# A change to a kernel

A Trainium2 kernel in raw Bass. Each change is traced through the code before it is run; then its result is given, and at the end why.

## The inputs

The reference program's inputs, by name, type and shape:

~~~text
x: float32 [2, 128, 256]
ctx_1024: float32 [2, 2048, 128]
mask_BxS2_bf1: bool [2, 2048]
L0_xattn_Wq: float32 [256, 2048]
L0_xattn_Wk: float32 [128, 1024]
L0_xattn_Wv: float32 [128, 1024]
L0_xattn_Wo: float32 [2048, 256]
L0_attn_w_qkv: float32 [256, 768]
L0_attn_w_out: float32 [256, 256]
L0_attn_q_gain: float32 [16]
L0_ffn_router_weight: float32 [8, 256]
L0_ffn_router_bias: float32 [8]
L0_ffn_gate_up_proj: float32 [8, 256, 512]
L0_ffn_gate_up_proj_bias: float32 [8, 512]
L0_ffn_down_proj: float32 [8, 256, 256]
L0_ffn_down_proj_bias: float32 [8, 256]
~~~

## The kernel

This version passes the check below. Parts that the changes do not touch are left out, as marked.

~~~python
import concourse.bass as bass
from concourse import mybir
from contextlib import ExitStack
import math
def perceiver_block(nc, x, ctx, mask, Wq, Wk, Wv, Wo, w_qkv, w_out, q_gain, router_w, router_b,
                    gate_up, gate_up_bias, down, down_bias, rope, out):
    f32, f32r, bf16, u8 = mybir.dt.float32, mybir.dt.float32r, mybir.dt.bfloat16, mybir.dt.uint8
    ALU, ACT, AX = mybir.AluOpType, mybir.ActivationFunctionType, mybir.AxisListType
    P = 128
    B, T, D = x.shape
    KEYS, DV = ctx.shape[1], ctx.shape[2]
    DC = D // P
    H = Wq.shape[1] // P
    G = Wk.shape[1] // P
    KB = KEYS // P
    PAIRS = B * G
    SH = 16
    SD = D // SH
    E, TWO_I = gate_up.shape[0], gate_up.shape[2]
    IC = TWO_I // 2 // P
    SCALE = 1.0 / math.sqrt(P)
    MASKED = 3.0e38
    CAUSAL = -3.0e38
    LN_EPS, UNIT_EPS = 1e-5, 1e-6
    ALPHA, LIMIT = 1.702, 7.0
    es = ExitStack()
    with es:
        at = {"next": (nc.sbuf_base + 63) // 64 * 64}
        def size(dt):
            return {f32: 4, f32r: 4, bf16: 2, u8: 1}[dt]
        def sb(name, shape, dt, over=None):
            n = size(dt)
            for s in shape[1:]:
                n *= s
            n = (n + 31) // 32 * 32
            if over is None:
                offset = at["next"]
                at["next"] += n
            else:
                offset = over["next"]
                over["next"] += n
                assert over["next"] <= over["end"], name
            return nc.alloc_sbuf_tensor_at(name, shape, dt, offset=offset)
        def region(nbytes):
            start = at["next"]
            at["next"] += nbytes
            return lambda skip=0: {"next": start + skip, "end": start + nbytes}
        def sem(name):
            return es.enter_context(nc.semaphore(name))
# ... lines 50 to 54 left out
        att_acc = sb("att_acc", [P, B, 2, D], f32)
        w_qkv_s = sb("w_qkv_s", [P, DC, 3 * D], f32)
        w_out_s = sb("w_out_s", [P, DC, D], f32)
        gain_b = sb("gain_b", [P, SH], f32)
        rope_s = sb("rope_s", [P, 2, SD], f32)
        router_wT = sb("router_wT", [P, DC, E], f32)
        router_bb = sb("router_bb", [P, E], f32)
        gu_biasT = sb("gu_biasT", [P, IC, 2, E], f32)
        down_b = sb("down_b", [E, D], f32)
        causal = sb("causal", [P, P], f32)
        lower = sb("lower", [P, E, E], f32)
        minus_half = sb("minus_half", [P, 2 * SH], f32)
        ln_st = sb("ln_st", [P, 3, B, 6], f32)
        ln_mv = sb("ln_mv", [P, 3, B, 2], f32)
        ln_ve = sb("ln_ve", [P, 3, B], f32)
        ln_rs = sb("ln_rs", [P, 3, B], f32)
        row_max = sb("row_max", [P, 2, 8], f32)
        neg_max = sb("neg_max", [P, 2, 2], f32)
        row_sum = sb("row_sum", [P, 2, 4], f32)
        head_sum = sb("head_sum", [P, 2, 2], f32)
        head_inv = sb("head_inv", [P, 2, 2], f32)
        q_pair = sb("q_pair", [P, 2 * P], f32)
        u_s = sb("u_s", [P, 2 * P], f32)
# ... lines 78 to 118 left out
        EA, DA = 3, 2
# ... lines 120 to 132 left out
        part = KB * P * 4
        def per_row(name, shape, dt, piece, skip):
            out_ = []
            for b in range(B):
                o = r_ctx((2 * piece + b) * part + skip)
                out_.append(sb(f"{name}{b}", [P] + shape, dt, o))
                assert o["next"] <= r_ctx()["next"] + (2 * piece + b + 1) * part, name
            return out_
# ... lines 141 to 143 left out
        h1 = per_row("h1", [D], f32, 0, 7168)
        sq = per_row("sq", [2 * D], f32, 1, 0)
        res = per_row("res", [D], f32, 1, 0)
        hT1 = per_row("hT1", [DC * P], f32, 1, 2048)
# ... lines 148 to 151 left out
        yT = per_row("yT", [DC * P], f32, 1, 7168)
        sm1 = per_row("sm1", [SH, P], f32, 2, 0)
        p1T = per_row("p1T", [2, 4, P], f32, 3, 0)
        x1 = per_row("x1", [D], f32, 3, 4096)
        x2 = per_row("x2", [D], f32, 3, 5120)
        hT2 = per_row("hT2", [DC, T], f32, 3, 6144)
# ... lines 158 to 160 left out
        norm_s = per_row("norm_s", [4, 2 * SH], f32, 0, 7168)
# ... lines 162 to 164 left out
        gap = per_row("gap", [4], f32, 1, 1088)
        rank = per_row("rank", [E], f32, 1, 1120)
# ... lines 167 to 169 left out
        ps = es.enter_context(nc.psum_tensor("ps", [P, 8 * 512], f32))
        def bank(k, n=512):
            return ps[:, 512 * k:512 * k + n]
# ... lines 173 to 185 left out
        u_ready, u_copied, proj_ready, proj_added = sem("u_ready"), sem("u_copied"), sem("proj_ready"), sem("proj_added")
        sums_ready, inv_ready = sem("sums_ready"), sem("inv_ready")
# ... lines 188 to 192 left out
        def engines_of(task):
            kind, n = task
            if kind == "ctx":
                return ("act", "dve")
            if kind == "wp":
                return ("act",) if n % 2 else ("dve",)
            return ("act",) if kind in on_act else ("dve",)
        def evacuated(task):
            e = engines_of(task)[-1]
            upto = prep[:prep.index(task) + 1]
            return (prep_act if e == "act" else prep_dve), sum(e in engines_of(t) for t in upto)
        n_act = sum("act" in engines_of(t) for t in prep)
        n_dve = sum("dve" in engines_of(t) for t in prep)
        def pair_loop(eng, body):
            body(0, 0)
            body(1, 1)
            with eng.Fori(1, G // 2) as two:
                body(two * 2, 2)
                body(two * 2 + 1, 3)
            for m in range(G, PAIRS + 2):
                body(m, m)
        def wait_above(eng, s, value, at_value):
            if at_value > 0:
                eng.wait_ge(s, value)
        def live(p):
            return 0 <= p < PAIRS
        def norm_count(n, b):
            return b if n == 0 else B + 2 * b + n - 1
        def norm_stats(dve, n, b, src):
            k = norm_count(n, b)
            dve.bn_stats(ln_st[:, n, b, :], src).then_inc(ln_stat, 1)
            dve.wait_ge(ln_stat, k + 1)
            dve.bn_aggr(ln_mv[:, n, b, :], ln_st[:, n, b, :]).then_inc(ln_aggr, 1)
            dve.wait_ge(ln_aggr, k + 1)
            dve.tensor_scalar(ln_ve[:, n, b:b + 1], ln_mv[:, n, b, 1:2], LN_EPS, None, ALU.add).then_inc(ln_var, 1)
        def norm_root(pool, n, b):
            k = norm_count(n, b)
            pool.wait_ge(ln_var, k + 1)
            pool.tensor_tensor(ln_rs[:, n, b:b + 1], ln_ve[:, n, b:b + 1], minus_half[:, 0:1], ALU.pow).then_inc(ln_rstd, 1)
        def norm_apply(dve, n, b, src, dst):
            k = norm_count(n, b)
            dve.wait_ge(ln_rstd, k + 1)
            dve.tensor_scalar(dst, src, ln_mv[:, n, b, 0:1], ln_rs[:, n, b:b + 1], ALU.subtract, ALU.mult).then_inc(ln_out, 1)
        s_ = {name: sem(name) for name in (
            "qkz_clear", "norm_sums", "norm_inv", "up_min", "up_ready", "qk_pe", "squares", "self_nb",
            "self_exp", "self_pT", "self_y", "pT_act", "gap", "gap_exp", "gate_min", "tanh_ready",
            "res_added", "att_sum", "x1_ready", "norm_a", "norm_gain", "normed", "rotated", "qk_final",
            "self_scores", "self_max", "pT_dve", "self_inv", "y_ready", "self_proj", "x2_ready",
            "router_ready", "lg", "top", "cmp", "before", "above", "ranked", "gap_one", "second", "gap_inv",
            "both", "gates_ready", "gatesT", "gatesT_copied", "bias_ready", "res_init", "gu_pe", "glu",
            "down_ready", "act_ready", "hT1_pe", "hT1_ready", "v_pe", "v_ready", "qkTa_ready", "qkTb_ready",
            "yT_pe", "yT_ready", "hT2_pe", "hT2_ready", "qkTa_pe", "qkTb_pe",)}.__getitem__
        A_BANK, B_BANK = 2, 3
        def run_steps(eng, step, steps):
            for name, n in steps:
                step(eng, name, n)
        SELF = ["x1", "h1", "hT1", "qk", "v", "gain", "unit", "rope", "qkTa", "qkTb", "S0", "S1", "S2", "S3",
                "T0", "T1", "Y0", "T2", "Y1", "T3", "Y2", "Y3", "y", "yT", "proj", "h2", "hT2", "router", "rank", "weigh",
                "gT", "bias"]
        SELF_0 = [(name, 0) for name in SELF]
        BESIDE = {}
        for n, step in enumerate(SELF_0):
            BESIDE[G + 2 + n // 8, n % 8] = [step]
        TAIL = [(name, 1) if isinstance(name, str) else ("expert", name) for name in (
            "x1", "h1", 0, "hT1", "qk", 1, "v", "gain", "unit", "rope", 2, "qkTa", "qkTb", "S0", 3, "S1", "S2", "S3", 4,
            "T0", "T1", "Y0", "T2", 5, "Y1", "T3", "Y2", "Y3", 6, "y", "yT", 7, "proj", "h2", "hT2", "router", 8, "rank",
            "weigh", "gT", 9, "bias", 10, 11, 12, 13, 14, 15, 16, 17)]
        def pool_step(pool, name, b):
            if name == "x1":
                pool.wait_ge(proj_added, G * (b + 1))
                pool.memset(qkz[b][:, :, :], 0.0).then_inc(s_("qkz_clear"), 1)
                norm_root(pool, 1, b)
            elif name == "qk":
                pool.wait_ge(s_("norm_sums"), b + 1)
                pool.tensor_tensor(norm_s[b][:, 2, :], norm_s[b][:, 1, :], minus_half[:, :], ALU.pow).then_inc(s_("norm_inv"), 1)
            elif name == "proj":
                norm_root(pool, 2, b)
            elif name == "expert" and b < B * E:
                pool.wait_ge(s_("up_min"), b + 1)
                pool.tensor_scalar(up_1[:, b % 2, :], up_c[:, b % 2, :], -LIMIT, 1.0, ALU.max, ALU.add).then_inc(s_("up_ready"), 1)
        def act_step(act, name, b):
            def copy_out(wait_for, dst, src, done):
                act.wait_ge(s_(wait_for), b + 1)
                act.activation(dst, src, ACT.Copy).then_inc(s_(done), 1)
            if name == "hT1":
                copy_out("hT1_pe", hT1[b][:, :], bank(A_BANK, DC * P), "hT1_ready")
            elif name == "qk":
                act.wait_ge(s_("qk_pe"), b + 1)
                act.activation(sq[b][:, :], bank(B_BANK), ACT.Square).then_inc(s_("squares"), 1)
            elif name == "v":
                copy_out("v_pe", v1[b][:, :], bank(A_BANK, D), "v_ready")
# ... lines 284 to 287 left out
            elif name[0] == "S":
                g = int(name[1])
                act.wait_ge(s_("self_nb"), 4 * b + g + 1)
                for n in range(4 * g, 4 * g + 4):
                    last = act.activation(sm1[b][:, n, :], sm1[b][:, n, :], ACT.Exp, bias=stat_s[:, b, 1, n:n + 1],
                                          accum_out=stat_s[:, b, 2, n:n + 1])
                last.then_inc(s_("self_exp"), 1)
            elif name in ("T0", "T2"):
                g = int(name[1])
                act.wait_ge(s_("self_pT"), 4 * b + g + 1)
                if g == 2:
                    act.wait_ge(s_("self_y"), 4 * b + 1)
                act.activation(p1T[b][:, 0, :, :], bank(A_BANK), ACT.Copy).then_inc(s_("pT_act"), 1)
            elif name == "yT":
                copy_out("yT_pe", yT[b][:, :], bank(A_BANK, DC * P), "yT_ready")
            elif name == "hT2":
                copy_out("hT2_pe", hT2[b][:, :, :], bank(A_BANK, DC * P), "hT2_ready")
            elif name == "rank":
                act.wait_ge(s_("gap"), b + 1)
                act.activation(gap[b][:, 1:2], gap[b][:, 0:1], ACT.Exp).then_inc(s_("gap_exp"), 1)
            elif name == "expert" and b < B * E:
                act.wait_ge(s_("gate_min"), b + 1)
                act.activation(tanh_s[:, b % 2, :], gate_s[:, b % 2, :], ACT.Tanh, scale=ALPHA / 2).then_inc(s_("tanh_ready"), 1)
            elif name == "expert" and b == B * E:
                store(act, 0)
        def store(act, b=B - 1):
            act.wait_ge(s_("res_added"), E * (b + 1))
            act.dma_start(out[b], res[b][:, :]).then_inc(out_stored, 16)
            if b == B - 1:
                act.wait_ge(out_stored, 16 * B)
        def dve_step(dve, name, b):
            if name == "x1":
                dve.wait_ge(proj_added, G * (b + 1))
                dve.tensor_tensor(y1[b][:, :], att_acc[:, b, 0, :], att_acc[:, b, 1, :], ALU.add).then_inc(s_("att_sum"), 1)
                dve.wait_ge(s_("att_sum"), b + 1)
                dve.scalar_tensor_tensor(out=x1[b][:, :], in0=y1[b][:, :], scalar=attend[:, b:b + 1], in1=xt[:, b, :],
                                         op0=ALU.mult, op1=ALU.add).then_inc(s_("x1_ready"), 1)
                dve.wait_ge(s_("x1_ready"), b + 1)
                norm_stats(dve, 1, b, x1[b][:, :])
            elif name == "h1":
                norm_apply(dve, 1, b, x1[b][:, :], h1[b][:, :])
            elif name == "qk":
                dve.wait_ge(s_("squares"), b + 1)
                dve.tensor_reduce(norm_s[b][:, 0, :], sq[b][:, :].rearrange("p (h d) -> p h d", d=SD), AX.X, ALU.add).then_inc(s_("norm_a"), 1)
                dve.wait_ge(s_("norm_a"), b + 1)
                dve.tensor_scalar(norm_s[b][:, 1, :], norm_s[b][:, 0, :], UNIT_EPS, None, ALU.add).then_inc(s_("norm_sums"), 1)
            elif name == "unit":
                dve.wait_ge(s_("norm_inv"), b + 1)
                dve.wait_ge(small_in, 16 * 6)
                dve.tensor_tensor(norm_s[b][:, 3, 0:SH], norm_s[b][:, 2, 0:SH], gain_b[:, :], ALU.mult)
                dve.tensor_copy(norm_s[b][:, 3, SH:2 * SH], norm_s[b][:, 2, SH:2 * SH]).then_inc(s_("norm_gain"), 1)
                dve.wait_ge(s_("norm_gain"), b + 1)
                dve.wait_ge(s_("qkz_clear"), b + 1)
                qk_v = bank(B_BANK).rearrange("p (w n two d) -> p w n two d", w=2, two=2, d=SD)
                rg_v = norm_s[b][:, 3, :].rearrange("p (w n two) -> p w n two", w=2, two=2)
                for w in range(2):
                    dve.tensor_tensor(even[b][:, w], qk_v[:, w, :, 0, :], rg_v[:, w, :, 0:1].broadcast_to([P, SH // 2, SD]), ALU.mult)
                    dst = qkz[b][:, 1 + w, :].rearrange("p (n two d) -> p n two d", two=2, d=SD)
                    last = dve.tensor_tensor(dst[:, :, 1, :], qk_v[:, w, :, 1, :], rg_v[:, w, :, 1:2].broadcast_to([P, SH // 2, SD]), ALU.mult)
                last.then_inc(s_("normed"), 1)
            elif name == "rope":
                dve.wait_ge(s_("normed"), b + 1)
                ev = even[b][:, :, :, :].rearrange("p w n d -> p (w n) d")
                ra = rot_a[b][:, :, :, :].rearrange("p w n d -> p (w n) d")
                rb = rot_b[b][:, :, :, :].rearrange("p w n d -> p (w n) d")
                HD = SD // 2
                dve.tensor_tensor(ra, ev, rope_s[:, 0:1, :].broadcast_to([P, SH, SD]), ALU.mult)
                dve.tensor_tensor(rb[:, :, 0:HD], ev[:, :, HD:SD], rope_s[:, 1:2, 0:HD].broadcast_to([P, SH, HD]), ALU.mult)
                dve.tensor_tensor(rb[:, :, HD:SD], ev[:, :, 0:HD], rope_s[:, 1:2, HD:SD].broadcast_to([P, SH, HD]), ALU.mult)\
                    .then_inc(s_("rotated"), 1)
                dve.wait_ge(s_("rotated"), b + 1)
                for w in range(2):
                    dst = qkz[b][:, 2 * w, :].rearrange("p (n two d) -> p n two d", two=2, d=SD)
                    last = dve.tensor_tensor(dst[:, :, 0, :], rot_a[b][:, w], rot_b[b][:, w], ALU.add)
                last.then_inc(s_("qk_final"), 1)
            elif name[0] == "S":
                g = int(name[1])
                dve.wait_ge(consts_ready, 2)
                dve.wait_ge(s_("self_scores"), 4 * b + g + 1)
                for r in range(4):
                    n = 4 * g + r
                    last = dve.tensor_tensor_reduce(sm1[b][:, n, :], bank(A_BANK + g % 2)[:, r * P:(r + 1) * P], causal[:, :],
                                                    1.0, CAUSAL, ALU.add, ALU.max, stat_s[:, b, 0, n:n + 1])
                last.then_inc(s_("self_max"), 1)
                dve.wait_ge(s_("self_max"), 4 * b + g + 1)
                dve.tensor_scalar(stat_s[:, b, 1, 4 * g:4 * g + 4], stat_s[:, b, 0, 4 * g:4 * g + 4], -1.0, None, ALU.mult)\
# ... lines 374 to 380 left out
            elif name == "y":
# ... lines 382 to 388 left out
                for c in range(2):
                    for r in range(2):
                        last = dve.tensor_tensor(o_v[:, c, :, r, :], y_v[:, c, :, r, :],
                                                 l_v[:, c, :, r:r + 1].broadcast_to([P, 4, SD]), ALU.mult)
                last.then_inc(s_("y_ready"), 1)
            elif name == "proj":
                dve.wait_ge(s_("self_proj"), b + 1)
                dve.tensor_tensor(x2[b][:, :], x1[b][:, :], bank(B_BANK, D), ALU.add).then_inc(s_("x2_ready"), 1)
                dve.wait_ge(s_("x2_ready"), b + 1)
                norm_stats(dve, 2, b, x2[b][:, :])
            elif name == "h2":
                norm_apply(dve, 2, b, x2[b][:, :], h1[b][:, :])
            elif name == "router":
                dve.wait_ge(s_("router_ready"), b + 1)
                dve.tensor_tensor(lg[b][:, :], bank(B_BANK, E), router_bb[:, :], ALU.add).then_inc(s_("lg"), 1)
                dve.wait_ge(s_("lg"), b + 1)
                dve.max(top[b][:, :], lg[b][:, :]).then_inc(s_("top"), 1)
# ... lines 406 to 409 left out
                dve.wait_ge(s_("top"), b + 1)
                dve.tensor_tensor(gap[b][:, 0:1], top[b][:, 1:2], top[b][:, 0:1], ALU.subtract).then_inc(s_("gap"), 1)
            elif name == "rank":
                dve.wait_ge(s_("cmp"), b + 1)
                dve.tensor_tensor(cmp_b[b][:, :, :], cmp_b[b][:, :, :], lower[:, :, :], ALU.mult).then_inc(s_("before"), 1)
                dve.wait_ge(s_("before"), b + 1)
                dve.tensor_tensor(cmp_a[b][:, :, :], cmp_a[b][:, :, :], cmp_b[b][:, :, :], ALU.add).then_inc(s_("above"), 1)
                dve.wait_ge(s_("above"), b + 1)
                dve.tensor_reduce(rank[b][:, :], cmp_a[b][:, :, :], AX.X, ALU.add).then_inc(s_("ranked"), 1)
            elif name == "weigh":
                dve.wait_ge(s_("gap_exp"), b + 1)
                dve.tensor_scalar(gap[b][:, 2:3], gap[b][:, 1:2], 1.0, None, ALU.add).then_inc(s_("gap_one"), 1)
                dve.wait_ge(s_("ranked"), b + 1)
                dve.tensor_scalar(pick[b][:, 0, :], rank[b][:, :], 1.0, gap[b][:, 1:2], ALU.is_equal, ALU.mult).then_inc(s_("second"), 1)
                dve.wait_ge(s_("gap_one"), b + 1)
                dve.reciprocal(gap[b][:, 3:4], gap[b][:, 2:3]).then_inc(s_("gap_inv"), 1)
                dve.wait_ge(s_("second"), b + 1)
                dve.scalar_tensor_tensor(out=pick[b][:, 1, :], in0=rank[b][:, :], scalar=0.0, in1=pick[b][:, 0, :],
                                         op0=ALU.is_equal, op1=ALU.add).then_inc(s_("both"), 1)
                dve.wait_ge(s_("gap_inv"), b + 1)
                dve.wait_ge(s_("both"), b + 1)
                dve.tensor_scalar(gates[b][:, 0, :], pick[b][:, 1, :], gap[b][:, 3:4], None, ALU.mult)
                dve.tensor_scalar(gates[b][:, 1, :], pick[b][:, 1, :], gap[b][:, 3:4], 0.5, ALU.mult, ALU.mult).then_inc(s_("gates_ready"), 1)
            elif name == "gT":
                dve.wait_ge(s_("gatesT"), b + 1)
# ... lines 435 to 470 left out
        def pe_step(pe, name, b):
# ... lines 472 to 558 left out
            elif name == "expert":
# ... lines 560 to 578 left out
                if n >= 2:
# ... lines 580 to 584 left out
                    if o >= 2:
                        pe.wait_ge(s_("res_added"), o - 1)
                    w = down_a[:, e] if e < DA else down_b_[:, e - DA]
                    for ic in range(IC):
# ... lines 589 to 593 left out
        def _(sp):
# ... lines 595 to 597 left out
            for b in range(B):
                if b == 0:
                    sp.dma_start(ctx_s[:, 0:KB, :], ctx_v[:, 0]).then_inc(ctx_in[0], 16)
                    for i in range(4):
                        w = H * P // 4
                        sp.dma_start(wq_s[:, :, i * w:(i + 1) * w],
                                     Wq.rearrange("(c p) n -> p c n", p=P)[:, :, i * w:(i + 1) * w]).then_inc(wq_in[i], 16)
                else:
                    sp.dma_start(ctx_s[:, KB:2 * KB, :], ctx_v[:, 1]).then_inc(ctx_in[1], 16)
            sp.dma_start(wv_s[:, :], Wv).then_inc(wv_in, 16)
            sp.dma_start(wo_s[:, :, :], Wo.rearrange("(h p) n -> p h n", p=P)).then_inc(wo_in, 16)
# ... lines 609 to 626 left out
        def _(pool):
            pool.memset(ident[:, :], 0.0).then_inc(pool_set, 1)
            pool.memset(minus_half[:, :], -0.5).then_inc(pool_set, 1)
            pool.memset(causal[:, :], 0.0).then_inc(pool_set, 1)
            pool.memset(lower[:, :, :], 1.0).then_inc(pool_set, 1)
# ... lines 632 to 640 left out
            def split_ctx(j):
                part = slice(4 * j, 4 * j + 4)
                pool.wait_ge(ctx_rounded, j + 1)
                pool.tensor_tensor(ctx_lo[:, part, :], ctx_s[:, part, :], ctx_hi[:, part, :].bitcast(f32), ALU.subtract)\
                    .then_inc(ctx_split, 1)
            def split_q(m, par, m_at):
                if m_at >= 2:
                    pool.wait_ge(scores_ready, 8 * (m - 1))
                wait_above(pool, q_split_ready, m, m_at)
                src = qp[:, bass.ds(m * (2 * P), 2 * P)]
                pool.tensor_copy(q_pair[:, :], src)
                pool.tensor_copy(qs_hi[:, par, :], src).then_inc(q_hi_ready, 1)
                pool.wait_ge(q_hi_ready, m + 1)
                pool.tensor_tensor(qs_lo[:, par, :], q_pair[:, :], qs_hi[:, par, :].bitcast(f32), ALU.subtract)\
                    .then_inc(q_split_ready, 1)
# ... lines 656 to 658 left out
            pool.wait_ge(s, v)
            split_q(0, 0, 0)
            split_q(1, 1, 1)
            with pool.Fori(1, G // 2) as two:
                split_q(two * 2, 0, 2)
                split_q(two * 2 + 1, 1, 3)
            for m in range(G, PAIRS):
                split_q(m, m % 2, m)
                if m == G + 3:
                    run_steps(pool, pool_step, [("x1", 0), ("qk", 0)])
                if m == G + 5:
                    run_steps(pool, pool_step, [("proj", 0)])
            run_steps(pool, pool_step, TAIL)
        @block.tensor
        def _(pe):
            pe.wait_ge(ident_ready, 1)
            for k, task in enumerate(prep):
                kind, n = task
                if k >= 8:
                    s, v = evacuated(prep[k - 8])
                    pe.wait_ge(s, v)
                bk = bank(k % 8)
                if kind in ("wkT", "wvT"):
                    pe.wait_ge(wk_in if kind == "wkT" else wv_in, 16)
                    src = wk_s if kind == "wkT" else wv_s
                    for i in range(4):
# ... lines 685 to 733 left out
            def body(m, a):
                par = a % 2
                for i in range(8):
                    if live(a):
                        b, h = a // G, i // 4
                        if i == 0:
                            pe.wait_ge(q_split_ready, m + 1)
                        wait_above(pe, scores_drained, 8 * m + i - 1, 8 * a + i - 1)
                        dst = bank(i % 2)
                        keys = slice((i % 4) * 512, (i % 4 + 1) * 512)
                        qh, ql = qs_hi[:, par, h * P:(h + 1) * P], qs_lo[:, par, h * P:(h + 1) * P]
                        pe.matmul(dst, qh, ctxT_hi[:, b, keys], start=True, stop=False)
                        pe.matmul(dst, qh, ctxT_lo[:, b, keys], start=False, stop=False)
                        mm = pe.matmul(dst, ql, ctxT_hi[:, b, keys], start=False, stop=True)
                        mm.then_inc(scores_ready, 1)
                    d = 1 if i >= 2 else 2
                    t = (i - 2) % 8
                    if live(a - d) or live(a - (1 if i >= 4 else 2)):
                        wait_above(pe, lo_ready, 8 * m + i - 11, 8 * a + i - 11)
                    if live(a - d):
                        if t % 4 == 0:
                            pe.wait_ge(exps, 4 * (m - d) + 3 + t // 4)
                        for j in range(4):
                            kb, h = 2 * t + j // 2, j % 2
                            mm = pe.transpose(bank(4 + t % 2)[:, j * P:(j + 1) * P],
                                              probs[:, (a - d) % 2, h, kb * P:(kb + 1) * P], ident[:, :])
                        mm.then_inc(pT_ready, 1)
                    d = 1 if i >= 4 else 2
                    t = (i - 4) % 8
                    if live(a - d):
                        b = (a - d) // G
                        if t == 0:
                            wait_above(pe, u_copied, m - d, a - d)
                        for j in range(2):
                            kb = 2 * t + j
                            hi, lo = pT_hi[:, t % 4, j * 2 * P:(j + 1) * 2 * P], pT_lo[:, t % 4, j * 2 * P:(j + 1) * 2 * P]
                            ch, cl = ctx_hi[:, b * KB + kb, :], ctx_lo[:, b * KB + kb, :]
                            pe.matmul(bank(6, 2 * P), ch, hi, start=(kb == 0), stop=False)
                            pe.matmul(bank(6, 2 * P), ch, lo, start=False, stop=False)
                            mm = pe.matmul(bank(6, 2 * P), cl, hi, start=False, stop=(kb == KB - 1))
                        if t == 7:
                            mm.then_inc(u_ready, 1)
                    if i == 6 and live(a - 2):
                        b = (a - 2) // G
                        pe.wait_ge(u_copied, m - 1)
                        wait_above(pe, proj_added, m - 2, a - 2)
                        for h in range(2):
                            w = wprime_v[:, bass.ds((m - 2 - G * b) * (2 * D) + h * D, D)]
                            mm = pe.matmul(bank(7)[:, h * D:(h + 1) * D], u_s[:, h * P:(h + 1) * P], w, start=True, stop=True)
                        mm.then_inc(proj_ready, 1)
                    run_steps(pe, pe_step, BESIDE.get((m, i), ()) if isinstance(m, int) else ())
            wprime_v = wprime[:, :, :].rearrange("p h n -> p (h n)")
            pair_loop(pe, body)
            run_steps(pe, pe_step, TAIL)
        @block.scalar
        def _(act):
            act.dma_start(mask_u8[:, :, :].rearrange("p b n -> p (b n)"), mask.rearrange("b n -> (b n)").partition_broadcast(P)).then_inc(mask_in, 16)
            act.dma_start(gu_bias[:, :], gate_up_bias).then_inc(small_in, 16)
            act.dma_start(router_s[:, :], router_w).then_inc(small_in, 16)
            act.dma_start(router_bb[:, :], router_b.partition_broadcast(P)).then_inc(small_in, 16)
            act.dma_start(gain_b[:, :], q_gain.partition_broadcast(P)).then_inc(small_in, 16)
            act.dma_start(rope_s[:, :, :], rope).then_inc(small_in, 16)
            act.dma_start(down_b[:, :], down_bias).then_inc(small_in, 16)
            for k, task in enumerate(prep):
# ... lines 798 to 800 left out
                if kind == "ctx":
                    if n % 4 == 0:
                        act.wait_ge(ctx_in[n // 4], 16)
                    act.activation(ctx_hi[:, 4 * n:4 * n + 4, :], ctx_s[:, 4 * n:4 * n + 4, :], ACT.Copy).then_inc(ctx_rounded, 1)
                act.wait_ge(prep_pe, k + 1)
                bk = bank(k % 8)
# ... lines 807 to 811 left out
                    o_ = qT[:, n % 2, :]
                elif kind == "wvT":
                    o_ = wvT[:, 4 * n:4 * n + 4, :].rearrange("p g c -> p (g c)")
                elif kind == "wp":
                    o_ = wprime[:, 2 * n:2 * n + 2, :].rearrange("p g c -> p (g c)")
                act.activation(o_, bk, ACT.Copy).then_inc(prep_act, 1)
            act.wait_ge(ctx_split, 8)
            def body(m, a):
                for i in range(8):
                    if i == 4 and live(a - 2):
                        act.wait_ge(u_ready, m - 1)
                        act.activation(u_s[:, :], bank(6, 2 * P), ACT.Copy).then_inc(u_copied, 1)
                    d = 1 if i >= 2 else 2
                    t = (i - 2) % 8
                    if live(a - d):
                        act.wait_ge(pT_ready, 8 * m + i - 9)
                        act.activation(pT_hi[:, t % 4, :], bank(4 + t % 2), ACT.Copy).then_inc(hi_ready, 1)
                    if i % 2 == 1:
                        d, h, half = (0, 0, (i - 5) // 2) if i >= 5 else (1, 1, (i - 1) // 2)
                        if live(a - d):
                            par, c = (a - d) % 2, 2 * h + half
                            act.wait_ge(nb_ready, 2 * (m - d) + h + 1)
                            act.activation(probs[:, par, h, half * 1024:(half + 1) * 1024],
                                           scores[:, h, half * 1024:(half + 1) * 1024], ACT.Exp,
                                           bias=neg_max[:, par, h:h + 1], scale=SCALE,
                                           accum_out=row_sum[:, par, c:c + 1]).then_inc(exps, 1)
                    run_steps(act, act_step, BESIDE.get((m, i), ()) if isinstance(m, int) else ())
            pair_loop(act, body)
            run_steps(act, act_step, TAIL)
            store(act)
        @block.vector
        def _(dve):
            dve.memset(att_acc[:, :, :, :], 0.0).then_inc(acc_clear, 1)
            dve.wait_ge(x_in, 16)
            for b in range(B):
                norm_stats(dve, 0, b, xt[:, b, :])
            for b in range(B):
                norm_apply(dve, 0, b, xt[:, b, :], h0[:, b, :])
            for k, task in enumerate(prep):
# ... lines 851 to 854 left out
                if kind == "ctx":
# ... lines 856 to 860 left out
                    if n == 3:
                        dve.wait_ge(mask_in, 16)
                        dve.tensor_scalar(mask_bias[:, :, :], mask_u8[:, :, :], 1.0, MASKED, ALU.subtract, ALU.mult).then_inc(mask_ready, 1)
                        dve.tensor_reduce(attend[:, :], mask_u8[:, :, :], AX.X, ALU.max).then_inc(mask_ready, 1)
                    continue
# ... lines 866 to 874 left out
                elif kind == "qp":
                    for b in range(B):
                        last = dve.tensor_copy(qp[:, (b * G + n) * 2 * P:(b * G + n + 1) * 2 * P].rearrange("p (h t) -> p h t", h=2),
                                               bk.rearrange("p (h b t) -> p h b t", h=2, b=B)[:, :, b, :])
                    last.then_inc(prep_dve, 1)
                    continue
                elif kind == "wp":
                    o_ = wprime[:, 2 * n:2 * n + 2, :].rearrange("p g c -> p (g c)")
                dve.tensor_copy(o_, bk).then_inc(prep_dve, 1)
            dve.wait_ge(ctx_split, 8)
            dve.wait_ge(mask_ready, 2)
            dve.wait_ge(acc_clear, 2)
            def body(m, a):
                for i in range(8):
                    d = 1 if i >= 2 else 2
                    t = (i - 2) % 8
                    if live(a):
                        dve.wait_ge(scores_ready, 8 * m + i + 1)
                        wait_above(dve, exps, 4 * m + i // 2 - 3, 4 * a + i // 2 - 3)
                        wait_above(dve, scores_drained, 8 * m + i, 8 * a + i)
                    if live(a - d):
                        dve.wait_ge(hi_ready, 8 * m + i - 9)
                        dve.tensor_tensor(pT_lo[:, t % 4, :], bank(4 + t % 2), pT_hi[:, t % 4, :].bitcast(f32),
                                          ALU.subtract).then_inc(lo_ready, 1)
                    if live(a):
                        b, h, par = a // G, i // 4, a % 2
                        keys = slice((i % 4) * 512, (i % 4 + 1) * 512)
                        dve.tensor_tensor_reduce(scores[:, h, keys], bank(i % 2), mask_bias[:, b, keys], 1.0,
                                                 row_max[:, par, i - 1:i] if i % 4 else -MASKED,
                                                 ALU.add, ALU.max, row_max[:, par, i:i + 1]).then_inc(scores_drained, 1)
                        if i % 4 == 3:
                            dve.wait_ge(scores_drained, 8 * m + i + 1)
                            dve.tensor_scalar(neg_max[:, par, h:h + 1], row_max[:, par, i:i + 1], -SCALE, None,
                                              ALU.mult).then_inc(nb_ready, 1)
                    if i == 6 and live(a - 1):
                        par = (a - 1) % 2
                        dve.wait_ge(exps, 4 * m)
                        dve.tensor_reduce(head_sum[:, par, :], row_sum[:, par, :].rearrange("p (h two) -> p h two", two=2),
                                          AX.X, ALU.add).then_inc(sums_ready, 1)
                        dve.wait_ge(sums_ready, m)
                        dve.reciprocal(head_inv[:, par, :], head_sum[:, par, :]).then_inc(inv_ready, 1)
                    if i == 7 and live(a - 2):
                        b, par = (a - 2) // G, a % 2
                        dve.wait_ge(proj_ready, m - 1)
                        wait_above(dve, proj_added, m - 2, a - 2)
                        dve.wait_ge(inv_ready, m - 1)
                        for h in range(2):
                            last = dve.scalar_tensor_tensor(out=att_acc[:, b, h, :], in0=bank(7)[:, h * D:(h + 1) * D],
                                                            scalar=head_inv[:, par, h:h + 1], in1=att_acc[:, b, h, :],
                                                            op0=ALU.mult, op1=ALU.add)
                        last.then_inc(proj_added, 1)
                    run_steps(dve, dve_step, BESIDE.get((m, i), ()) if isinstance(m, int) else ())
            pair_loop(dve, body)
            run_steps(dve, dve_step, TAIL)
_INS = ['x', 'ctx_1024', 'mask_BxS2_bf1', 'L0_xattn_Wq', 'L0_xattn_Wk', 'L0_xattn_Wv', 'L0_xattn_Wo', 'L0_attn_w_qkv',
        'L0_attn_w_out', 'L0_attn_q_gain', 'L0_ffn_router_weight', 'L0_ffn_router_bias', 'L0_ffn_gate_up_proj',
        'L0_ffn_gate_up_proj_bias', 'L0_ffn_down_proj', 'L0_ffn_down_proj_bias']
_OUTS = [((2, 128, 256), 'float32')]
def _rope_table(tokens=128, width=16, base=10000.0):
    import numpy as _np
    half = width // 2
    freq = _np.float32(base) ** (-_np.arange(half, dtype=_np.float32) / _np.float32(half))
    theta = _np.arange(tokens, dtype=_np.float32)[:, None] * freq[None, :]
    c, s = _np.cos(theta), _np.sin(theta)
    return _np.stack([_np.concatenate([c, c], 1), _np.concatenate([-s, s], 1)], 1).astype(_np.float32)
def kernel(**inputs):
# ... lines 941 to 946 left out
    for name in _INS + ['rope']:
# ... lines 948 to 951 left out
        args.append(nc.dram_tensor(f"in_{name}_dram", a.shape, _mybir.dt.from_np(a.dtype), kind="ExternalInput").ap())
    for i, (shape, dtype) in enumerate(_OUTS):
        dt = _mybir.dt.from_np(_np.dtype(dtype))
        args.append(nc.dram_tensor(f"out_{i}_dram", shape, dt, kind="ExternalOutput").ap())
# ... lines 956 to 960 left out
~~~

## The check

Each version is built for the chip and then run in the instruction-level simulator with its race detector on. The run must end, and the outputs must be finite and agree with the reference within bounds. A version can fail by a data race, a semaphore race, a deadlock, NaN or inf, wrong values, a read of memory that it has not written, or a refusal by the build. The simulator fills memory that was never written with NaN and refuses most reads of bytes that still belong to an earlier tile.

## Change 1, to the kernel above

~~~diff
--- before.py
+++ after.py
@@ -4,7 +4,7 @@
 import math
 def perceiver_block(nc, x, ctx, mask, Wq, Wk, Wv, Wo, w_qkv, w_out, q_gain, router_w, router_b,
                     gate_up, gate_up_bias, down, down_bias, rope, out):
-    f32, f32r, bf16, u8 = mybir.dt.float32, mybir.dt.float32r, mybir.dt.bfloat16, mybir.dt.uint8
+    f32, i32, f32r, bf16, u8 = mybir.dt.float32, mybir.dt.int32, mybir.dt.float32r, mybir.dt.bfloat16, mybir.dt.uint8
     ALU, ACT, AX = mybir.AluOpType, mybir.ActivationFunctionType, mybir.AxisListType
     P = 128
     B, T, D = x.shape
@@ -22,6 +22,7 @@
     MASKED = 3.0e38
     CAUSAL = -3.0e38
     LN_EPS, UNIT_EPS = 1e-5, 1e-6
+    ROOT_BITS = float(0x5F3759DF)
     ALPHA, LIMIT = 1.702, 7.0
     es = ExitStack()
     with es:
@@ -63,7 +64,7 @@
         down_b = sb("down_b", [E, D], f32)
         causal = sb("causal", [P, P], f32)
         lower = sb("lower", [P, E, E], f32)
-        minus_half = sb("minus_half", [P, 2 * SH], f32)
+        minus_half = sb("minus_half", [P, 1], f32)
         ln_st = sb("ln_st", [P, 3, B, 6], f32)
         ln_mv = sb("ln_mv", [P, 3, B, 2], f32)
         ln_ve = sb("ln_ve", [P, 3, B], f32)
@@ -234,9 +235,9 @@
             dve.wait_ge(ln_rstd, k + 1)
             dve.tensor_scalar(dst, src, ln_mv[:, n, b, 0:1], ln_rs[:, n, b:b + 1], ALU.subtract, ALU.mult).then_inc(ln_out, 1)
         s_ = {name: sem(name) for name in (
-            "qkz_clear", "norm_sums", "norm_inv", "up_min", "up_ready", "qk_pe", "squares", "self_nb",
-            "self_exp", "self_pT", "self_y", "pT_act", "gap", "gap_exp", "gate_min", "tanh_ready",
-            "res_added", "att_sum", "x1_ready", "norm_a", "norm_gain", "normed", "rotated", "qk_final",
+            "qkz_clear", "up_min", "up_ready", "qk_pe", "squares", "self_nb", "self_exp", "self_pT",
+            "self_y", "pT_act", "gap", "gap_exp", "gate_min", "tanh_ready", "res_added", "root_y", "root_u",
+            "att_sum", "x1_ready", "norm_a", "norm_sums", "norm_gain", "normed", "rotated", "qk_final",
             "self_scores", "self_max", "pT_dve", "self_inv", "y_ready", "self_proj", "x2_ready",
             "router_ready", "lg", "top", "cmp", "before", "above", "ranked", "gap_one", "second", "gap_inv",
             "both", "gates_ready", "gatesT", "gatesT_copied", "bias_ready", "res_init", "gu_pe", "glu",
@@ -246,15 +247,22 @@
         def run_steps(eng, step, steps):
             for name, n in steps:
                 step(eng, name, n)
-        SELF = ["x1", "h1", "hT1", "qk", "v", "gain", "unit", "rope", "qkTa", "qkTb", "S0", "S1", "S2", "S3",
-                "T0", "T1", "Y0", "T2", "Y1", "T3", "Y2", "Y3", "y", "yT", "proj", "h2", "hT2", "router", "rank", "weigh",
-                "gT", "bias"]
-        SELF_0 = [(name, 0) for name in SELF]
-        BESIDE = {}
-        for n, step in enumerate(SELF_0):
-            BESIDE[G + 2 + n // 8, n % 8] = [step]
+        SELF_0 = [
+            ("x1", "dve", 0), ("h1", "dve", 1), ("hT1", "pe", 2), ("hT1", "act", 3), ("qk", "pe", 4), ("qk", "act", 5),
+            ("v", "pe", 5), ("v", "act", 6), ("qk", "dve", 7), ("inv1", "dve", 8), ("inv2", "dve", 9), ("unit", "dve", 10),
+            ("rope", "dve", 11), ("qkTa", "pe", 12), ("qkTa", "act", 13), ("qkTb", "pe", 13), ("qkTb", "act", 14),
+            ("S0", "pe", 15), ("S0", "dve", 16), ("S0", "act", 17), ("S1", "pe", 17), ("S1", "dve", 18), ("S1", "act", 19),
+            ("S2", "pe", 19), ("S2", "dve", 20), ("S2", "act", 21), ("S3", "pe", 21), ("S3", "dve", 22), ("S3", "act", 23),
+            ("T0", "pe", 23), ("T0", "act", 24), ("T1", "pe", 25), ("Y0", "pe", 26), ("T1", "dve", 26), ("T2", "pe", 27),
+            ("Y1", "pe", 28), ("T2", "act", 28), ("T3", "pe", 29), ("Y2", "pe", 30), ("T3", "dve", 30), ("Y3", "pe", 31),
+            ("y", "dve", 32), ("yT", "pe", 33), ("yT", "act", 34), ("proj", "pe", 35), ("proj", "dve", 36), ("h2", "dve", 38),
+            ("hT2", "pe", 39), ("hT2", "act", 40), ("router", "pe", 41), ("router", "dve", 42), ("rank", "act", 43),
+            ("rank", "dve", 43), ("weigh", "dve", 44), ("gT", "pe", 45), ("gT", "dve", 46), ("bias", "pe", 47), ("bias", "dve", 48)]
+        def beside(eng, m, i):
+            return [(name, 0) for name, e, slot in SELF_0 if e == eng and m == G + 2 + slot // 8 and i == slot % 8] \
+                if isinstance(m, int) else []
         TAIL = [(name, 1) if isinstance(name, str) else ("expert", name) for name in (
-            "x1", "h1", 0, "hT1", "qk", 1, "v", "gain", "unit", "rope", 2, "qkTa", "qkTb", "S0", 3, "S1", "S2", "S3", 4,
+            "x1", "h1", 0, "hT1", "qk", 1, "v", "inv1", "inv2", "unit", "rope", 2, "qkTa", "qkTb", "S0", 3, "S1", "S2", "S3", 4,
             "T0", "T1", "Y0", "T2", 5, "Y1", "T3", "Y2", "Y3", 6, "y", "yT", 7, "proj", "h2", "hT2", "router", 8, "rank",
             "weigh", "gT", 9, "bias", 10, 11, 12, 13, 14, 15, 16, 17)]
         def pool_step(pool, name, b):
@@ -262,9 +270,6 @@
                 pool.wait_ge(proj_added, G * (b + 1))
                 pool.memset(qkz[b][:, :, :], 0.0).then_inc(s_("qkz_clear"), 1)
                 norm_root(pool, 1, b)
-            elif name == "qk":
-                pool.wait_ge(s_("norm_sums"), b + 1)
-                pool.tensor_tensor(norm_s[b][:, 2, :], norm_s[b][:, 1, :], minus_half[:, :], ALU.pow).then_inc(s_("norm_inv"), 1)
             elif name == "proj":
                 norm_root(pool, 2, b)
             elif name == "expert" and b < B * E:
@@ -315,6 +320,14 @@
             act.dma_start(out[b], res[b][:, :]).then_inc(out_stored, 16)
             if b == B - 1:
                 act.wait_ge(out_stored, 16 * B)
+        def newton(dve, b, k):
+            y, s, u = norm_s[b][:, 2, :], norm_s[b][:, 1, :], norm_s[b][:, 0, :]
+            dve.wait_ge(s_("root_y"), 4 * b + k + 1)
+            dve.scalar_tensor_tensor(out=u, in0=y, scalar=-0.5, in1=y, op0=ALU.mult, op1=ALU.mult).then_inc(s_("root_u"), 1)
+            dve.wait_ge(s_("root_u"), 6 * b + 2 * k + 1)
+            dve.tensor_tensor(u, u, s, ALU.mult).then_inc(s_("root_u"), 1)
+            dve.wait_ge(s_("root_u"), 6 * b + 2 * k + 2)
+            dve.scalar_tensor_tensor(out=y, in0=u, scalar=1.5, in1=y, op0=ALU.add, op1=ALU.mult).then_inc(s_("root_y"), 1)
         def dve_step(dve, name, b):
             if name == "x1":
                 dve.wait_ge(proj_added, G * (b + 1))
@@ -331,8 +344,14 @@
                 dve.tensor_reduce(norm_s[b][:, 0, :], sq[b][:, :].rearrange("p (h d) -> p h d", d=SD), AX.X, ALU.add).then_inc(s_("norm_a"), 1)
                 dve.wait_ge(s_("norm_a"), b + 1)
                 dve.tensor_scalar(norm_s[b][:, 1, :], norm_s[b][:, 0, :], UNIT_EPS, None, ALU.add).then_inc(s_("norm_sums"), 1)
+                dve.wait_ge(s_("norm_sums"), b + 1)
+                dve.tensor_scalar(norm_s[b][:, 2, :].bitcast(i32), norm_s[b][:, 1, :].bitcast(i32), -0.5, ROOT_BITS,
+                                  ALU.mult, ALU.add).then_inc(s_("root_y"), 1)
+                newton(dve, b, 0)
+            elif name in ("inv1", "inv2"):
+                newton(dve, b, int(name[3]))
             elif name == "unit":
-                dve.wait_ge(s_("norm_inv"), b + 1)
+                dve.wait_ge(s_("root_y"), 4 * (b + 1))
                 dve.wait_ge(small_in, 16 * 6)
                 dve.tensor_tensor(norm_s[b][:, 3, 0:SH], norm_s[b][:, 2, 0:SH], gain_b[:, :], ALU.mult)
                 dve.tensor_copy(norm_s[b][:, 3, SH:2 * SH], norm_s[b][:, 2, SH:2 * SH]).then_inc(s_("norm_gain"), 1)
@@ -665,7 +684,7 @@
             for m in range(G, PAIRS):
                 split_q(m, m % 2, m)
                 if m == G + 3:
-                    run_steps(pool, pool_step, [("x1", 0), ("qk", 0)])
+                    run_steps(pool, pool_step, [("x1", 0)])
                 if m == G + 5:
                     run_steps(pool, pool_step, [("proj", 0)])
             run_steps(pool, pool_step, TAIL)
@@ -762,26 +781,24 @@
                     t = (i - 4) % 8
                     if live(a - d):
                         b = (a - d) // G
-                        if t == 0:
-                            wait_above(pe, u_copied, m - d, a - d)
+                        u_bank = bank(6 + (a - d) % 2, 2 * P)
                         for j in range(2):
                             kb = 2 * t + j
                             hi, lo = pT_hi[:, t % 4, j * 2 * P:(j + 1) * 2 * P], pT_lo[:, t % 4, j * 2 * P:(j + 1) * 2 * P]
                             ch, cl = ctx_hi[:, b * KB + kb, :], ctx_lo[:, b * KB + kb, :]
-                            pe.matmul(bank(6, 2 * P), ch, hi, start=(kb == 0), stop=False)
-                            pe.matmul(bank(6, 2 * P), ch, lo, start=False, stop=False)
-                            mm = pe.matmul(bank(6, 2 * P), cl, hi, start=False, stop=(kb == KB - 1))
+                            pe.matmul(u_bank, ch, hi, start=(kb == 0), stop=False)
+                            pe.matmul(u_bank, ch, lo, start=False, stop=False)
+                            mm = pe.matmul(u_bank, cl, hi, start=False, stop=(kb == KB - 1))
                         if t == 7:
                             mm.then_inc(u_ready, 1)
                     if i == 6 and live(a - 2):
                         b = (a - 2) // G
                         pe.wait_ge(u_copied, m - 1)
-                        wait_above(pe, proj_added, m - 2, a - 2)
                         for h in range(2):
                             w = wprime_v[:, bass.ds((m - 2 - G * b) * (2 * D) + h * D, D)]
-                            mm = pe.matmul(bank(7)[:, h * D:(h + 1) * D], u_s[:, h * P:(h + 1) * P], w, start=True, stop=True)
+                            mm = pe.matmul(bank(6 + a % 2)[:, h * D:(h + 1) * D], u_s[:, h * P:(h + 1) * P], w, start=True, stop=True)
                         mm.then_inc(proj_ready, 1)
-                    run_steps(pe, pe_step, BESIDE.get((m, i), ()) if isinstance(m, int) else ())
+                    run_steps(pe, pe_step, beside('pe', m, i))
             wprime_v = wprime[:, :, :].rearrange("p h n -> p (h n)")
             pair_loop(pe, body)
             run_steps(pe, pe_step, TAIL)
@@ -818,14 +835,14 @@
             act.wait_ge(ctx_split, 8)
             def body(m, a):
                 for i in range(8):
-                    if i == 4 and live(a - 2):
-                        act.wait_ge(u_ready, m - 1)
-                        act.activation(u_s[:, :], bank(6, 2 * P), ACT.Copy).then_inc(u_copied, 1)
                     d = 1 if i >= 2 else 2
                     t = (i - 2) % 8
                     if live(a - d):
                         act.wait_ge(pT_ready, 8 * m + i - 9)
                         act.activation(pT_hi[:, t % 4, :], bank(4 + t % 2), ACT.Copy).then_inc(hi_ready, 1)
+                    if i == 4 and live(a - 2):
+                        act.wait_ge(u_ready, m - 1)
+                        act.activation(u_s[:, :], bank(6 + a % 2, 2 * P), ACT.Copy).then_inc(u_copied, 1)
                     if i % 2 == 1:
                         d, h, half = (0, 0, (i - 5) // 2) if i >= 5 else (1, 1, (i - 1) // 2)
                         if live(a - d):
@@ -835,7 +852,7 @@
                                            scores[:, h, half * 1024:(half + 1) * 1024], ACT.Exp,
                                            bias=neg_max[:, par, h:h + 1], scale=SCALE,
                                            accum_out=row_sum[:, par, c:c + 1]).then_inc(exps, 1)
-                    run_steps(act, act_step, BESIDE.get((m, i), ()) if isinstance(m, int) else ())
+                    run_steps(act, act_step, beside('act', m, i))
             pair_loop(act, body)
             run_steps(act, act_step, TAIL)
             store(act)
@@ -884,10 +901,23 @@
             dve.wait_ge(ctx_split, 8)
             dve.wait_ge(mask_ready, 2)
             dve.wait_ge(acc_clear, 2)
+            def add_head(m, a, h):
+                b, par = (a - 2) // G, a % 2
+                if h == 0:
+                    dve.wait_ge(proj_ready, m - 1)
+                    wait_above(dve, proj_added, m - 2, a - 2)
+                    dve.wait_ge(inv_ready, m - 1)
+                last = dve.scalar_tensor_tensor(out=att_acc[:, b, h, :], in0=bank(6 + a % 2)[:, h * D:(h + 1) * D],
+                                                scalar=head_inv[:, par, h:h + 1], in1=att_acc[:, b, h, :],
+                                                op0=ALU.mult, op1=ALU.add)
+                if h == 1:
+                    last.then_inc(proj_added, 1)
             def body(m, a):
                 for i in range(8):
                     d = 1 if i >= 2 else 2
                     t = (i - 2) % 8
+                    if i == 7 and live(a - 2):
+                        add_head(m, a, 0)
                     if live(a):
                         dve.wait_ge(scores_ready, 8 * m + i + 1)
                         wait_above(dve, exps, 4 * m + i // 2 - 3, 4 * a + i // 2 - 3)
@@ -914,16 +944,8 @@
                         dve.wait_ge(sums_ready, m)
                         dve.reciprocal(head_inv[:, par, :], head_sum[:, par, :]).then_inc(inv_ready, 1)
                     if i == 7 and live(a - 2):
-                        b, par = (a - 2) // G, a % 2
-                        dve.wait_ge(proj_ready, m - 1)
-                        wait_above(dve, proj_added, m - 2, a - 2)
-                        dve.wait_ge(inv_ready, m - 1)
-                        for h in range(2):
-                            last = dve.scalar_tensor_tensor(out=att_acc[:, b, h, :], in0=bank(7)[:, h * D:(h + 1) * D],
-                                                            scalar=head_inv[:, par, h:h + 1], in1=att_acc[:, b, h, :],
-                                                            op0=ALU.mult, op1=ALU.add)
-                        last.then_inc(proj_added, 1)
-                    run_steps(dve, dve_step, BESIDE.get((m, i), ()) if isinstance(m, int) else ())
+                        add_head(m, a, 1)
+                    run_steps(dve, dve_step, beside('dve', m, i))
             pair_loop(dve, body)
             run_steps(dve, dve_step, TAIL)
 _INS = ['x', 'ctx_1024', 'mask_BxS2_bf1', 'L0_xattn_Wq', 'L0_xattn_Wk', 'L0_xattn_Wv', 'L0_xattn_Wo', 'L0_attn_w_qkv',
~~~

### Trace

1. Hunks in order.
- Adds dtype `i32` and constant `ROOT_BITS`.
- `minus_half` shrinks from [P, 32] to [P, 1].
- Semaphores: `norm_inv` goes, `root_y` and `root_u` come, a net of one more.
- `BESIDE` is replaced by `SELF_0` with (name, engine, slot) and `beside`. The tail gets "inv1", "inv2" for "gain".
- `pool_step` loses "qk".
- New `newton` works on `norm_s` rows 0, 1, 2 with `root_y`, `root_u`.
- DVE "qk" gets the integer seed and one Newton round. "inv1" and "inv2" are the others. "unit" waits on `root_y`.
- The pool loop at `G + 3` drops ("qk", 0). The line for `G + 5` is context.
- PE: U goes to bank 6 + (a-d)%2 and the projection to bank 6 + a%2. Two waits (`u_copied` at t == 0, `proj_added`) go.
- ACT: the `u_s` copy moves after the `pT_hi` copy and reads the alternating bank.
- DVE: the accumulation is split by `add_head` around the score work of i = 7.

2. `minus_half`: the remaining printed readers are `norm_root`, with `minus_half[:, 0:1]`. The memset covers `[:, :]`, which is now one column. Every byte read is written, and its consumer stays on Pool.

3. Newton counts. Per b, `root_y` gets one from the seed and one from each of k = 0, 1, 2, so 4. `wait_ge(root_y, 4 * b + k + 1)` asks 1, 2, 3 for b = 0 and 5, 6, 7 for b = 1. `root_u` gets 2 per round, 6 per b; the waits are 6b+2k+1 and 6b+2k+2. For b = 0, k = 2 they are 5 and 6. "unit" waits for 4 and 8. All match.

4. Newton values. u = -0.5·y·y, then u·s, then y·(u+1.5), which is the reciprocal square root step. The seed reads the bits of s as an integer, multiplies by -0.5 and adds 0x5F3759DF. The Vector ALU computes in fp32, and the Trainium skill says integers are exact only below 2^24, so the seed is off by around a hundred units in the last place at most. A seed error of about 3% goes to about 0.2%, then 5e-6, then fp32 rounding. Is the seed read before s is written? No: `wait_ge(s_("norm_sums"), b + 1)` stands in front. Row 0 is overwritten as u only after the eps addition has completed, by that same wait.

5. `norm_s` lies at piece 0, skip 7168, over `h1` (1024 bytes). `h1` is read by PE for hT1. The first `norm_s` write waits on `squares`, which follows `qk_pe`, issued by PE after the hT1 step. Matmuls complete in program order, by the Trainium skill. `h2` rewrites `h1` long after the last read of `norm_s` in "unit". The exact lines of `pe_step` are left out; the order shown suffices.

6. PE banks. Take body m = 5, traced with a = 3, which has the same parity. For i < 4, U of pair 3 goes to bank 7. From i = 4, U of pair 4 goes to bank 6. At i = 6 the projection of pair 3 goes to bank 7, after `wait_ge(u_copied, m - 1)` = 4, which says ACT copied pair 3. Bank 6 at i = 4 held the projection of pair 2, read by DVE at body 4, i = 7. Is that read ordered with the new U, now that both waits are gone? PE at i = 4 waits `lo_ready` ≥ 8·5+4-11 = 33. The 33rd `lo_ready` is pair 4, tile 0, made by DVE at body 5, i = 2, behind both `add_head` calls of body 4 on DVE. DVE is a strict FIFO, so the read comes first. The first trips with a = 1 have no earlier projection.

7. `u_s`: PE reads it at body m-1, i = 6. ACT rewrites it at body m, i = 4, after `u_ready` ≥ m-1, which PE increments at body m, i = 3, after that projection. Moving the copy behind `pT_hi` makes it wait first for `pT_ready` 8m-5. PE gives that at body m, i = 4, which needs `scores_drained` 8m+3 from DVE i = 2. No cycle there.

8. `add_head(m, a, 0)` precedes DVE's work of i = 7. It needs `proj_ready` m-1 from PE i = 6. PE i = 6 needs `scores_drained` 8m+5 (DVE i = 4) and `lo_ready` 8m-5 (DVE i = 4). Both are earlier on DVE. `inv_ready` m-1 came at body m-1, i = 6. `head_inv` parity a%2 differs from the (a-1)%2 written in this body. `att_acc` is ordered by `proj_added` m-2.

9. The new slots. `beside` places slot s at body G+2+s//8. Slot 0 (x1, dve) is at G+2, slot 36 (proj, dve) is at G+6, i = 4, and slot 48 (bias) is at G+8. The old list had "proj" as index 24, so it ran at G+5, i = 0. Bodies run to PAIRS+1 = 2G+1, so slot 48 exists only if G ≥ 7. The loop over pairs `Fori(1, G // 2)` with two bodies each makes G even, so G ≥ 8 is the only size at which this schedule can be complete.

10. Does the pool loop still fit? It reads: `split_q(m, m % 2, m)`, then `if m == G + 3:` x1, then `if m == G + 5:` `run_steps(pool, pool_step, [("proj", 0)])`. For x1 at G+3: `proj_added` ≥ G comes at DVE body G+1, and `ln_var` 3 at DVE body G+2, slot 0. Pool has already served splits through G+3, so these are reachable.

11. For proj at G+5: `norm_root(pool, 2, 0)` has k = B+0+2-1 = 3 and waits `ln_var` ≥ 4. The increments are two from n = 0, one from x1 of b = 0, and the fourth from DVE "proj" of b = 0. That step is now at body G+6, i = 4. Pool has issued splits 0..G+5, so `q_split_ready` stands at G+6.

12. DVE must pass body G+6, i = 0 to reach i = 4. With G = 8 and PAIRS = 16, a = 14 is live, so DVE waits `scores_ready` ≥ 8·14+1 = 113. PE at body 14, i = 0 does `pe.wait_ge(q_split_ready, m + 1)` = 15. The 15th increment is in `split_q(14)`, which Pool issues after the `ln_var` wait. Pool waits for DVE, DVE for PE, PE for Pool: a closed cycle. Can another writer raise `ln_var` to 4? Only `norm_stats` does, and its remaining b = 1 calls are in TAIL, after the bodies. Can `q_split_ready` come from elsewhere? Only `split_q` increments it. The old version had proj at G+5, whose split was already done, so it closed.

13. If G were 6, body G+6 would be dead for scores, but slot 48 at G+8 would never run, so the size does not rescue it.

14. Remaining places: slot order per engine keeps T0, T1, Y0, T2, Y1, T3, Y2, Y3 on PE, and ACT's T2 (28) follows Y0 (26), which it awaits. The `pe_step` and part of the `act_step` bodies are left out and are not needed.

15. Weighing: the bank rotation and Newton work close. The cycle of steps 11 and 12 holds on every schedule and is met in the seventh body of the second batch. A race before it has no printed support. The forecast is a deadlock with Pool at `ln_var` ≥ 4, PE at `q_split_ready` ≥ G+7 and DVE at `scores_ready`.

Verdict before the run: it deadlocks (chance of passing: 3 in 100).

### Result

The version deadlocked.

~~~text
DeadlockException: Deadlock detected!
simulate(): machine quiescent with 19 timeline(s) still parked — deadlock:
  core 0 I-1881: parked on SemWait { wait: SyncWait { sync_type: semaphore, id: 146, ant_name: Some("q_split_ready"), wait_mode: sem_ge_imm, wait_value: Some(15), wait_reg: None }, receive_overhead_ns: 12 }
  core 0 I-190: parked on SemWait { wait: SyncWait { sync_type: semaphore, id: 151, ant_name: Some("pT_ready"), wait_mode: sem_ge_imm, wait_value: Some(128), wait_reg: None }, receive_overhead_ns: 0 }
  core 0 I-3004: parked on SemWait { wait: SyncWait { sync_type: semaphore, id: 151, ant_name: Some("pT_ready"), wait_mode: sem_ge_imm, wait_value: Some(103), wait_reg: None }, receive_overhead_ns: 8 }
[cut]
~~~

## Trying a fix

Steps 11 and 12 found it: `q_split_ready` 15 is PE's wait at body 14, and `pT_ready` 103 is ACT's there; 128 has no printed line, and Pool and DVE fall in the cut. Pool's "proj" must follow `split_q(14)`, as DVE's now runs in body `G + 6`.

~~~diff
--- before.py
+++ after.py
@@ -686,5 +686,5 @@
                 if m == G + 3:
                     run_steps(pool, pool_step, [("x1", 0)])
-                if m == G + 5:
+                if m == G + 6:
                     run_steps(pool, pool_step, [("proj", 0)])
             run_steps(pool, pool_step, TAIL)
~~~

With G = 8, `split_q(14)` raises `q_split_ready` to 15 before Pool waits for `ln_var` 4, so body 14 reaches DVE's "proj" at i = 4. Only `split_q(15)` waits behind it, and body 15 is its first reader. "h2" at i = 6 then gets `ln_rstd`. No count or space changes. The remaining risk is a fault that the deadlock hid in the later slots, the tail or the integer seed, whose left-out partners cannot be checked. Chance of passing: 86 in 100.

The patched version passed the check.

The run confirms that the patch cures the fault: `split_q(14)` now precedes the `ln_var` wait. It is not shown on a chip, where the patched version was not run. It keeps the new slots and every other part of the change; no other printed Pool step needs moving. "Only `split_q(15)` waits behind it" is too narrow: Pool's `TAIL` waits there as well.

## Why change 1 failed

The rule comes from the code: a wait holds everything behind it in that engine's stream. So a wait on Pool may stand in front of a split only if what it awaits can come without that split. In the earlier passing kernel, DVE "proj" was index 24, body 13, i = 0, and Pool had already issued that body's split. A chip would hang too (not run): these are real semaphore waits that no timing can satisfy.

The trace in hindsight. The forecast was right. Steps 11 and 12 decided it, and they hold. Step 5 rests on left-out `pe_step` lines for where PE reads `h1`, and step 14 for where `self_y` is raised. The patched version keeps the bank rotation, the Newton rounds and the split `add_head`, so its pass agrees with steps 4 and 6 to 8, for this check only.

To carry over. When a schedule moves a step on one engine to a later loop body, recompute where the partner step on every other engine sits, and check that its wait does not stand in front of work that the moved step needs, directly or through other engines.
